# Graph phase: second set of split feature buffers with features prefetched one unit ahead; expert phase: longer lag between the two expert products

A Trainium2 kernel in raw Bass, reviewed for correctness before it was run.

## The reference

~~~python
import numpy as np
import jax
import jax.numpy as jnp
def _softmax(x, axis=-1):
    return jax.nn.softmax(x, axis=axis)
def _gelu(x):
    return jax.nn.gelu(x, approximate=True)
def _silu(x):
    return jax.nn.silu(x)
def _sigmoid(x):
    return jax.nn.sigmoid(x)
def _layernorm(x, axis=-1, eps=1e-05):
    m = jnp.mean(x, axis=axis, keepdims=True)
    v = jnp.var(x, axis=axis, keepdims=True)
    return (x - m) / jnp.sqrt(v + eps)
def _scatter_add(tgt, idx, src, axis=0):
    return tgt.at[idx].add(src)
def _segment_sum(src, seg, n):
    return jax.ops.segment_sum(src, seg, n)
kernel_name = 'mk_adj_ffn_d1_adj_r2_8a59fe'
def setup_inputs(seed: int=0):
    np.random.seed(seed)
    _w = jnp.asarray
    def _rec_inputs():
        import jax
        import jax.numpy as jnp
        _gk = jax.random.key(seed)
        x = 7.22e-05 + 1 * jax.random.normal(jax.random.fold_in(_gk, 1), (8, 2048, 128), jnp.float32)
        _w = (1.0 + jnp.arange(2048, dtype=jnp.float32)) ** (-0.5)
        _w = _w / _w.mean()
        _pij = jnp.clip(0.00390625 * _w[:, None] * _w[None, :], 0.0, 1.0)
        _a = jax.random.uniform(jax.random.fold_in(_gk, 2), (2048, 2048)) < _pij
        _a = jnp.logical_or(_a, jnp.swapaxes(_a, -1, -2))
        _a = jnp.logical_or(_a, jnp.eye(2048, dtype=bool))
        _af = _a.astype(jnp.float32)
        _af = _af * jax.random.uniform(jax.random.fold_in(_gk, 3), (2048, 2048), jnp.float32, 0.05, 0.119748)
        adj = _af
        return (x, adj)
    x, adj = _rec_inputs()
    def _L0_gnn_setup():
        import jax, jax.numpy as jnp
        import numpy as np
        B, N, F_IN, F_OUT = (8, 2048, 128, 128)
        key = jax.random.key(seed)
        k1, k2, k3 = jax.random.split(key, 3)
        H = jax.random.normal(k1, (B, N, F_IN), dtype=jnp.float32)
        W = jax.random.normal(k2, (F_IN, F_OUT), dtype=jnp.float32) * (1.0 / np.sqrt(F_IN))
        A = jax.random.normal(k3, (N, N), dtype=jnp.float32) * (1.414 * np.sqrt(2.0 / (N + N)))
        return {'H': H, 'W': W, 'A': A}
    _L0_gnn_all = _L0_gnn_setup()
    _L0_gnn_in = {k: v for k, v in _L0_gnn_all.items() if k in ('W',)}
    del _L0_gnn_all
    def _L0_ffn_setup():
        import jax, jax.numpy as jnp
        import numpy as np
        NUM_EXPERTS = 8
        TOP_K = 2
        B, S, D = (8, 4096, 128)
        def _moe(tokens, router_w, w1, b1, w2, b2):
            N = tokens.shape[0]
            E = router_w.shape[0]
            logits = tokens.astype(jnp.float32) @ router_w.astype(jnp.float32).T
            probs = jax.nn.softmax(logits, axis=-1)
            rw, re = jax.lax.top_k(probs, TOP_K)
            if TOP_K > 1:
                rw = rw / jnp.maximum(rw.sum(-1, keepdims=True), 1e-12)
            rw = rw.astype(tokens.dtype)
            combine = jnp.zeros((N, E), tokens.dtype).at[jnp.arange(N)[:, None], re].set(rw)
            out = tokens
            for e in range(E):
                h = jax.nn.gelu(tokens @ w1[e] + b1[e], approximate=False)
                y = h @ w2[e] + b2[e]
                out = out + combine[:, e:e + 1] * y
            return out
        key = jax.random.key(seed)
        ks = jax.random.split(key, 4)
        scale = 1.0 / np.sqrt(D).astype(np.float32)
        return {'input_embeddings': jax.random.normal(ks[0], (B, S, D), jnp.float32), 'router_w': jax.random.normal(ks[1], (NUM_EXPERTS, D), jnp.float32) * scale, 'w1': jax.random.normal(ks[2], (NUM_EXPERTS, D, D), jnp.float32) * scale, 'b1': jnp.zeros((NUM_EXPERTS, D), jnp.float32), 'w2': jax.random.normal(ks[3], (NUM_EXPERTS, D, D), jnp.float32) * scale, 'b2': jnp.zeros((NUM_EXPERTS, D), jnp.float32)}
    _L0_ffn_all = _L0_ffn_setup()
    _L0_ffn_in = {k: v for k, v in _L0_ffn_all.items() if k in ('router_w', 'w1', 'b1', 'w2', 'b2')}
    del _L0_ffn_all
    return {'x': x, 'adj': adj, 'L0_gnn_W': _L0_gnn_in['W'], 'L0_ffn_router_w': _L0_ffn_in['router_w'], 'L0_ffn_w1': _L0_ffn_in['w1'], 'L0_ffn_b1': _L0_ffn_in['b1'], 'L0_ffn_w2': _L0_ffn_in['w2'], 'L0_ffn_b2': _L0_ffn_in['b2']}
def reference(x, adj, L0_gnn_W, L0_ffn_router_w, L0_ffn_w1, L0_ffn_b1, L0_ffn_w2, L0_ffn_b2):
    import jax
    import jax.numpy as jnp
    def _L0_gnn_ref(H, W, A):
        import jax, jax.numpy as jnp
        import numpy as np
        B, N, F_IN, F_OUT = (8, 2048, 128, 128)
        HW = jnp.einsum('bnf,fo->bno', H, W)
        A_norm = jax.nn.relu((A + A.T) * 0.5)
        D = jnp.sum(A_norm, axis=1)
        D_safe = jnp.where(D > 0, D, 1.0)
        d_inv_sqrt = jnp.where(D > 0, D_safe ** (-0.5), 0.0)
        DAD = d_inv_sqrt[:, None] * A_norm * d_inv_sqrt[None, :]
        L_norm = jnp.eye(N, dtype=H.dtype) - DAD
        out = jnp.einsum('nm,bmo->bno', L_norm, HW)
        return jax.nn.relu(out)
    def _L0_ffn_ref(input_embeddings, router_w, w1, b1, w2, b2):
        import jax, jax.numpy as jnp
        import numpy as np
        NUM_EXPERTS = 8
        TOP_K = 2
        B, S, D = (8, 4096, 128)
        def _moe(tokens, router_w, w1, b1, w2, b2):
            N = tokens.shape[0]
            E = router_w.shape[0]
            logits = tokens.astype(jnp.float32) @ router_w.astype(jnp.float32).T
            probs = jax.nn.softmax(logits, axis=-1)
            rw, re = jax.lax.top_k(probs, TOP_K)
            if TOP_K > 1:
                rw = rw / jnp.maximum(rw.sum(-1, keepdims=True), 1e-12)
            rw = rw.astype(tokens.dtype)
            combine = jnp.zeros((N, E), tokens.dtype).at[jnp.arange(N)[:, None], re].set(rw)
            out = tokens
            for e in range(E):
                h = jax.nn.gelu(tokens @ w1[e] + b1[e], approximate=False)
                y = h @ w2[e] + b2[e]
                out = out + combine[:, e:e + 1] * y
            return out
        b, s, d = input_embeddings.shape
        tokens = input_embeddings.reshape(b * s, d)
        return _moe(tokens, router_w, w1, b1, w2, b2).reshape(b, s, d)
    x = x + _L0_gnn_ref(_layernorm(x, axis=-1), L0_gnn_W, adj)
    x = x + _L0_ffn_ref(_layernorm(x, axis=-1), L0_ffn_router_w, L0_ffn_w1, L0_ffn_b1, L0_ffn_w2, L0_ffn_b2)
    return x
_drawn_inputs = setup_inputs
def setup_inputs(seed=0):
    import zlib
    import numpy as np
    out = dict(_drawn_inputs(seed))
    spreads = {'L0_ffn_b1': (0.0, 0.354), 'L0_ffn_b2': (0.0, 0.1)}
    factors = {}
    for name, (base, spread) in spreads.items():
        noise = np.random.default_rng([zlib.crc32(name.encode()), seed]).standard_normal(out[name].shape)
        drawn = base * np.exp(spread * noise) if base else spread * noise
        out[name] = jnp.asarray(drawn.astype(out[name].dtype))
    for name, factor in factors.items():
        out[name] = (out[name] * factor).astype(out[name].dtype)
    return out
~~~

## The kernel before

This version passed the check below.

Parts that the change does not touch are left out, as marked.

~~~python
import concourse.bass as bass
from concourse import mybir
from contextlib import ExitStack
FP32 = mybir.dt.float32
FP32R = mybir.dt.float32r
U32 = mybir.dt.uint32
ALU = mybir.AluOpType
ACT = mybir.ActivationFunctionType
AX = mybir.AxisListType
P = 128
class Plan:
    pass
def gnn_moe_kernel(nc, x, adj, gnn_w, router_w, w1, b1, w2, b2, out):
    B, N, D = x.shape
    E = router_w.shape[0]
    MB = N // P
    CW = 512
    NC = N // CW
    Q = CW // P
    U = NC * B
    PAIRS = B // 2
    v = Plan()
# ... lines 23 to 26 left out
    v.s_dram = nc.dram_tensor("s_scratch", (NC, P, MB, CW), FP32, kind="Internal").ap()
    v.xn_dram = nc.dram_tensor("xn_scratch", (B, P, MB, D), FP32, kind="Internal").ap()
    v.z_dram = nc.dram_tensor("z_scratch", (U, P, 2, CW), FP32, kind="Internal").ap()
    v.c_dram = nc.dram_tensor("c_scratch", (U, 2 * E, CW), FP32, kind="Internal").ap()
    v.res_dram = nc.dram_tensor("res_scratch", (U, P, CW), FP32, kind="Internal").ap()
    ctx = ExitStack()
    with ctx:
# ... lines 34 to 44 left out
        def sem(name):
            return ctx.enter_context(nc.semaphore(name))
        v.banks = [ctx.enter_context(nc.psum_tensor(f"bank{i}", [P, 512], FP32)) for i in range(8)]
        v.ident = sb("ident", [P, P], FP32)
        v.ones = sb("ones", [P, P], FP32)
        v.neg_half = sb("neg_half", [P, MB], FP32)
        v.iota_e = sb("iota_e", [P, Q, E], FP32)
        v.gnn_w_sb = sb("gnn_w_sb", [P, P], FP32)
        v.rwt_sb = sb("rwt_sb", [P, E], FP32)
        v.b1_sb = sb("b1_sb", [P, E], FP32)
        v.d_row = sb("d_row", [P, N], FP32)
        v.d_col = sb("d_col", [P, 2 * MB], FP32)
        base = cursor[0]
        at = [base]
        v.low = [sb(f"low{i}", [P, N], FP32, at) for i in range(3)]
        v.up = [sb(f"up{i}", [P, MB - 1, P], FP32, at) for i in range(3)]
        v.total = [sb(f"total{i}", [P, CW], FP32, at) for i in range(4)]
        v.s_low = [sb(f"s_low{i}", [P, N], FP32, at) for i in range(2)]
        v.s_up = [sb(f"s_up{i}", [P, MB - 1, P], FP32, at) for i in range(2)]
        v.deg_low = sb("deg_low", [P, MB, NC], FP32, at)
        v.deg_up = sb("deg_up", [P, MB, MB], FP32, at)
        v.deg_parts = sb("deg_parts", [P, 2, MB], FP32, at)
        v.deg = sb("deg", [P, MB], FP32, at)
        v.deg_pos = sb("deg_pos", [P, MB], FP32, at)
        v.deg_safe = sb("deg_safe", [P, MB], FP32, at)
        v.deg_root = sb("deg_root", [P, MB], FP32, at)
        v.d_inv = sb("d_inv", [P, MB], FP32, at)
        v.diag_d = sb("diag_d", [P, Q, P], FP32, at)
        v.x_in = [sb(f"x_in{i}", [P, MB, P], FP32, at) for i in range(2)]
        v.xn_out = [sb(f"xn_out{i}", [P, MB, P], FP32, at) for i in range(2)]
        v.stats0 = sb("stats0", [P, MB, 6], FP32, at)
        v.mv0 = [sb(f"mv0{i}", [P, MB, 2], FP32, at) for i in range(2)]
        v.var_eps0 = sb("var_eps0", [P, MB], FP32, at)
        v.rstd0 = sb("rstd0", [P, MB], FP32, at)
        assert at[0] <= limit, at
        at = [base]
        v.l_hi = [sb(f"l_hi{i}", [P, MB, CW], FP32R, at) for i in range(2)]
        v.l_lo = [sb(f"l_lo{i}", [P, MB, CW], FP32R, at) for i in range(2)]
        v.s_st = sb("s_st", [P, Q, CW], FP32, at)
        v.xn_in = [sb(f"xn_in{i}", [P, MB // 2, P], FP32, at) for i in range(2)]
        v.x_hi = [sb(f"x_hi{i}", [P, MB // 2, P], FP32R, at) for i in range(2)]
        v.x_lo = [sb(f"x_lo{i}", [P, MB // 2, P], FP32R, at) for i in range(2)]
        v.x_res = sb("x_res", [P, Q, P], FP32, at)
        v.y_t = sb("y_t", [P, CW], FP32, at)
        v.x1 = sb("x1", [P, Q, P], FP32, at)
        v.z = sb("z", [P, Q, P], FP32, at)
        v.res = sb("res", [P, Q, P], FP32, at)
        v.z_t = sb("z_t", [P, CW], FP32, at)
        v.z_hl = sb("z_hl", [P, 2, CW], FP32R, at)
        v.stats = sb("stats", [P, Q, 6], FP32, at)
        v.mv = sb("mv", [P, Q, 2], FP32, at)
        v.var_eps = sb("var_eps", [P, Q], FP32, at)
        v.rstd = sb("rstd", [P, Q], FP32, at)
        v.logits = sb("logits", [P, Q, E], FP32, at)
        v.top_val = sb("top_val", [P, Q, 8], FP32, at)
        v.top_idx = sb("top_idx", [P, Q, 8], U32, at)
        v.top_idx_f = sb("top_idx_f", [P, Q, 2], FP32, at)
        v.shifted = sb("shifted", [P, Q, E], FP32, at)
        v.expo = sb("expo", [P, Q, E], FP32, at)
        v.is_1st = sb("is_1st", [P, Q, E], FP32, at)
        v.is_2nd = sb("is_2nd", [P, Q, E], FP32, at)
        v.is_top = sb("is_top", [P, Q, E], FP32, at)
        v.picked = sb("picked", [P, Q, E], FP32, at)
        v.sum_all = sb("sum_all", [P, Q], FP32, at)
        v.sum_top = sb("sum_top", [P, Q], FP32, at)
        v.guarded = sb("guarded", [P, Q], FP32, at)
        v.inv_top = sb("inv_top", [P, Q], FP32, at)
        v.gate = sb("gate", [P, Q, E], FP32, at)
        v.gate_hl = sb("gate_hl", [P, Q, 2 * E], FP32, at)
        v.gate_t = sb("gate_t", [2 * E, CW], FP32, at)
        assert at[0] <= limit, at
        at = [base]
        v.w_raw = sb("w_raw", [P, 2, E, P], FP32, at)
        v.b2_raw = sb("b2_raw", [P, P], FP32, at)
        v.pick_raw = sb("pick_raw", [P, E, P], FP32, at)
        v.w1_hi = sb("w1_hi", [P, E, P], FP32R, at)
        v.w1_lo = sb("w1_lo", [P, E, P], FP32R, at)
        v.w2_hi = sb("w2_hi", [P, E, P], FP32R, at)
        v.w2_lo = sb("w2_lo", [P, E, P], FP32R, at)
        v.b2_hi = sb("b2_hi", [P, P], FP32R, at)
        v.b2_lo = sb("b2_lo", [P, P], FP32R, at)
# ... lines 126 to 130 left out
        R = v.R = 4
# ... lines 132 to 141 left out
def build_setup(nc, sem, v):
    B, N, D, E, MB, CW, NC, Q = v.B, v.N, v.D, v.E, v.MB, v.CW, v.NC, v.Q
# ... lines 144 to 174 left out
    LNB = 4
    with nc.Block() as block:
# ... lines 177 to 198 left out
        @block.gpsimd
        def _(pool):
            pool.memset(ident[:, :], 0.0).then_inc(consts_made, 1)
            pool.memset(ones[:, :], 1.0).then_inc(consts_made, 1)
            pool.memset(v.neg_half[:, :], -0.5).then_inc(consts_made, 1)
            for e in range(E):
                pool.memset(v.iota_e[:, :, e:e + 1], float(e)).then_inc(consts_made, 1)
            pool.wait_ge(consts_made, 3 + E)
            pool.affine_select(out=ident[:, :], in_=ident[:, :], compare_op=ALU.not_equal, fill=1.0,
                               base=0, pattern=[[-1, P]], channel_multiplier=1).then_inc(consts_made, 1)
            pool.wait_ge(deg_ready, 6)
            pool.tensor_tensor(out=v.deg_root[:, :], in0=v.deg_safe[:, :], in1=v.neg_half[:, :],
                               op=ALU.pow).then_inc(root_ready, 1)
            with pool.Fori(0, B) as b:
                pool.wait_ge(ln_var, b + 1)
                pool.tensor_tensor(out=v.rstd0[:, :], in0=v.var_eps0[:, :], in1=v.neg_half[:, :],
                                   op=ALU.pow).then_inc(ln_rstd, 1)
        @block.scalar
        def _(act):
# ... lines 218 to 248 left out
            for c in range(NC):
                act.wait_ge(d_spread, c + 1)
                act.activation(v.d_row[:, c * CW:(c + 1) * CW], v.banks[4 + c % 2][:, :], ACT.Copy).then_inc(d_row_ready, 1)
            for s in range(2):
                act.wait_ge(low_out[s], 16 * sum(1 + (kk % Q != Q - 1 and kk >= Q) for kk in range(s, MB, 2)))
# ... lines 254 to 278 left out
        def _(dve):
# ... lines 280 to 311 left out
            dve.wait_ge(deg_ready, 7)
            for half in range(2):
                dve.tensor_scalar(v.d_col[:, half * MB:(half + 1) * MB], v.d_inv[:, :], -0.5, None, ALU.mult).then_inc(deg_ready, 1)
            for c in range(NC):
                if c:
# ... lines 317 to 320 left out
            def normalise(h, s):
# ... lines 322 to 332 left out
                for m in range(MB):
                    last = dve.tensor_scalar(v.xn_out[s][:, m, :], v.x_in[s][:, m, :], v.mv0[0][:, m, 0:1],
                                             v.rstd0[:, m:m + 1], ALU.subtract, ALU.mult)
                last.then_inc(xn_made, 1)
            for s in range(2):
# ... lines 338 to 342 left out
def wait(eng, semaphore, n):
    if not isinstance(n, int) or n > 0:
        eng.wait_ge(semaphore, n)
def build_graph(nc, sem, v):
    B, E, MB, CW, NC, Q, U, PAIRS = v.B, v.E, v.MB, v.CW, v.NC, v.Q, v.U, v.PAIRS
    ident = v.ident
    HB = MB // 2
    acc = [v.banks[0], v.banks[1]]
    ps_w, ps_z, ps_r, ps_c = v.banks[2], v.banks[3], v.banks[4], v.banks[5]
    xn_loaded = [sem(f"xn_loaded{i}") for i in range(2)]
    x_hi_done = sem("x_hi_done")
    x_lo_done = sem("x_lo_done")
    half_used = sem("half_used")
    s_loaded = sem("s_loaded")
    l_scaled = sem("l_scaled")
# ... lines 358 to 380 left out
    gate_turned = sem("gate_turned")
    gate_copied = sem("gate_copied")
    res_stored = sem("res_stored")
    z_stored = sem("z_stored")
    gate_stored = sem("gate_stored")
    gate_step = sem("gate_step")
    ROUTE_STEPS = 8
    def over_units(eng, body):
        for c in range(NC):
            for s in range(2):
                body(c, 0, s, B * c + s, False)
            end = PAIRS - (c == NC - 1)
            with eng.Fori(1, end) as p:
                for s in range(2):
                    body(c, p, s, 2 * p + (B * c + s), False)
        for s in range(2):
            body(NC - 1, PAIRS - 1, s, U - 2 + s, s == 1)
    with nc.Block() as block:
        @block.sync
        def _(sp):
            def load_s(c, r):
                first = (r + c) % NC * Q
                wait(sp, l_lo_done, NC * c + r)
                sp.dma_start(v.s_st[:, :, :], v.s_dram[c][:, first:first + Q, :]).then_inc(s_loaded, 16)
            def load_x(c, b, u, half):
                wait(sp, x_lo_done, 2 * u + half - 1)
                for i in range(2):
                    g = (c + 2 * half + i) % NC
                    sp.dma_start(v.xn_in[half][:, i * Q:(i + 1) * Q, :],
                                 v.xn_dram[b, :, g * Q:(g + 1) * Q, :]
                                 ).then_inc(xn_loaded[half], 16)
            load_s(0, 0)
            load_x(0, 0, 0, 0)
            load_s(0, 1)
            load_s(0, 2)
            load_x(0, 0, 0, 1)
            load_s(0, 3)
            for c, b in ((c, b) for c in range(NC) for b in range(B)):
                u = B * c + b
                if u:
                    load_x(c, b, u, 0)
                    load_x(c, b, u, 1)
                wait(sp, x1_done, u)
                sp.dma_start(v.x_res[:, :, :],
                             v.x[b, c * CW:(c + 1) * CW, :].rearrange("(q p) f -> p q f", p=P)
                             ).then_inc(x_res_in, 16)
                if b % 2 == 0 and c + 1 < NC:
                    load_s(c + 1, b // 2)
        @block.tensor
        def _(pe):
            def propagate(c, s, u, half, blocks):
                for i in blocks:
                    r = half * HB + i
                    xh, xl = v.x_hi[half][:, i, :], v.x_lo[half][:, i, :]
                    lh, ll = v.l_hi[c % 2][:, r, :], v.l_lo[c % 2][:, r, :]
                    pe.matmul(acc[s][:, :], xh, lh, start=(r == 0), stop=False)
                    pe.matmul(acc[s][:, :], xh, ll, start=False, stop=False)
                    last = pe.matmul(acc[s][:, :], xl, lh, start=False, stop=(r == MB - 1))
                if blocks[-1] == HB - 1:
                    last.then_inc(half_used, 1)
            def project(u):
                pe.wait_ge(acc_copied, u + 1)
                wait(pe, x1_done, u)
                for q in range(Q):
                    last = pe.matmul(ps_w[:, q * P:(q + 1) * P], v.y_t[:, q * P:(q + 1) * P], v.gnn_w_sb[:, :],
                                     start=True, stop=True)
                last.then_inc(w_done, 1)
            def turn_z(u):
                pe.wait_ge(z_done, u + 1)
                for q in range(Q):
                    last = pe.transpose(ps_z[:, q * P:(q + 1) * P], v.z[:, q, :], ident[:, :])
                last.then_inc(zt_done, 1)
            def route(u):
                pe.wait_ge(z_t_done, u + 1)
                wait(pe, logits_copied, u)
                for q in range(Q):
                    last = pe.matmul(ps_r[:, q * E:(q + 1) * E], v.z_t[:, q * P:(q + 1) * P], v.rwt_sb[:, :],
                                     start=True, stop=True)
                last.then_inc(logits_done, 1)
            def turn_gate(u):
                pe.wait_ge(gate_done, u + 1)
                wait(pe, gate_copied, u)
                for q in range(Q):
                    last = pe.transpose(ps_c[0:2 * E, q * P:(q + 1) * P], v.gate_hl[:, q, :], ident[:, :])
                last.then_inc(gate_turned, 1)
            def body(c, p, s, u, last):
                known = isinstance(u, int)
                if known and u == 0:
                    pe.wait_ge(l_lo_done, 1)
                elif known and s == 0 and p == 0:
                    pe.wait_ge(l_lo_done, NC * (c + 1))
                pe.wait_ge(x_lo_done, 2 * u + 1)
                wait(pe, acc_copied, u - 1)
                propagate(c, s, u, 0, range(0, Q))
                if not (known and u < 2):
                    turn_gate(u - 2)
                if not (known and u < 1):
                    project(u - 1)
                if known and u == 0:
                    pe.wait_ge(l_lo_done, 2)
                propagate(c, s, u, 0, range(Q, HB))
                pe.wait_ge(x_lo_done, 2 * u + 2)
                if known and u == 0:
                    pe.wait_ge(l_lo_done, 3)
                propagate(c, s, u, 1, range(0, Q))
                if not (known and u < 1):
                    turn_z(u - 1)
                if known and u == 0:
                    pe.wait_ge(l_lo_done, 4)
                propagate(c, s, u, 1, range(Q, HB))
                if not (known and u < 1):
                    route(u - 1)
            over_units(pe, body)
            turn_gate(U - 2)
            project(U - 1)
            turn_z(U - 1)
            route(U - 1)
            turn_gate(U - 1)
        @block.scalar
        def _(act):
            def l_high(c, r):
                act.wait_ge(l_made, NC * c + r + 1)
                if c >= 2:
                    act.wait_ge(half_used, 2 * B * (c - 1))
                act.activation(v.l_hi[c % 2][:, bass.ds(r * Q, Q), :], v.s_st[:, :, :], ACT.Copy).then_inc(l_hi_done, 1)
            def x_high(u, half, s):
                act.wait_ge(xn_loaded[half], 32 * u + 32)
                wait(act, half_used, 2 * u + half - 1)
                act.activation(v.x_hi[half][:, :, :], v.xn_in[half][:, :, :], ACT.Copy).then_inc(x_hi_done, 1)
            def copy_acc(u, s):
                act.wait_ge(half_used, 2 * u + 2)
                wait(act, w_done, u)
                act.activation(v.y_t[:, :], acc[s][:, :], ACT.Copy).then_inc(acc_copied, 1)
            def copy_z(u):
                act.wait_ge(zt_done, u + 1)
                wait(act, logits_done, u)
                wait(act, z_lo_done, u)
                act.activation(v.z_t[:, :], ps_z[:, :], ACT.Copy).then_inc(z_t_done, 1)
                wait(act, z_stored, 16 * u)
                act.wait_ge(z_t_done, u + 1)
                act.activation(v.z_hl[:, 0, :], v.z_t[:, :], ACT.Copy).then_inc(z_hi_done, 1)
            def copy_gate(u):
                act.wait_ge(gate_turned, u + 1)
                wait(act, gate_stored, 16 * u)
                act.activation(v.gate_t[:, :], ps_c[0:2 * E, :], ACT.Copy).then_inc(gate_copied, 1)
                act.wait_ge(gate_copied, u + 1)
                act.dma_start(v.c_dram[bass.ds(u, 1)].rearrange("a e n -> (a e) n"), v.gate_t[:, :]).then_inc(gate_stored, 16)
            def store_z(u):
                act.wait_ge(res_done, u + 1)
                act.dma_start(v.res_dram[bass.ds(u, 1)].rearrange("a p n -> (a p) n"),
                              v.res[:, :, :].rearrange("p q f -> p (q f)")).then_inc(res_stored, 16)
                act.wait_ge(z_hi_done, u + 1)
                act.wait_ge(z_lo_done, u + 1)
                act.dma_start(v.z_dram[bass.ds(u, 1)].rearrange("a p h n -> (a p) h n"),
                              v.z_hl[:, :, :].bitcast(FP32)).then_inc(z_stored, 16)
            def exps(u):
                act.wait_ge(shift_done, u + 1)
                act.activation(v.expo[:, :, :], v.shifted[:, :, :], ACT.Exp).then_inc(exp_done, 1)
            l_high(0, 0)
            x_high(0, 0, 0)
            l_high(0, 1)
            l_high(0, 2)
            def body(c, p, s, u, last):
                known = isinstance(u, int)
                x_high(u, 1, s)
                if known and u == 0:
                    l_high(0, 3)
                if not (known and u < 2):
                    exps(u - 2)
                if not (known and u < 2):
                    copy_gate(u - 2)
                if s == 1 and c + 1 < NC:
                    l_high(c + 1, p)
                if not (known and u < 1):
                    copy_z(u - 1)
                if not last:
                    x_high(u + 1, 0, 1 - s)
                if not (known and u < 1):
                    store_z(u - 1)
                copy_acc(u, s)
            over_units(act, body)
            exps(U - 2)
            copy_gate(U - 2)
            copy_z(U - 1)
            store_z(U - 1)
            exps(U - 1)
            copy_gate(U - 1)
            act.wait_ge(gate_stored, 16 * U)
            act.wait_ge(res_stored, 16 * U)
            act.wait_ge(z_stored, 16 * U)
        @block.gpsimd
        def _(pool):
            def l_low(c, r):
                pool.wait_ge(l_hi_done, NC * c + r + 1)
                pool.tensor_tensor(out=v.l_lo[c % 2][:, bass.ds(r * Q, Q), :], in0=v.s_st[:, :, :],
                                   in1=v.l_hi[c % 2][:, bass.ds(r * Q, Q), :].bitcast(FP32),
                                   op=ALU.subtract).then_inc(l_lo_done, 1)
            def x_low(u, half):
                pool.wait_ge(x_hi_done, 2 * u + half + 1)
                pool.tensor_tensor(out=v.x_lo[half][:, :, :], in0=v.xn_in[half][:, :, :],
                                   in1=v.x_hi[half][:, :, :].bitcast(FP32), op=ALU.subtract).then_inc(x_lo_done, 1)
            def rstds(u):
                pool.wait_ge(var_done, u + 1)
                pool.tensor_tensor(out=v.rstd[:, :], in0=v.var_eps[:, :], in1=v.neg_half[:, 0:Q],
                                   op=ALU.pow).then_inc(rstd_done, 1)
            l_low(0, 0)
            x_low(0, 0)
            l_low(0, 1)
            l_low(0, 2)
            def body(c, p, s, u, last):
                known = isinstance(u, int)
                x_low(u, 1)
                if known and u == 0:
                    l_low(0, 3)
                if not (known and u < 1):
                    rstds(u - 1)
                if s == 1 and c + 1 < NC:
                    l_low(c + 1, p)
                if not last:
                    x_low(u + 1, 0)
            over_units(pool, body)
            rstds(U - 1)
        @block.vector
        def _(dve):
            def make_l(c, r):
                dve.wait_ge(s_loaded, 16 * (NC * c + r + 1))
                diagonal = isinstance(r, int) and r == 0
                for j in range(Q):
                    last = dve.scalar_tensor_tensor(
                        out=v.s_st[:, j, :], in0=v.s_st[:, j, :], scalar=v.d_col[:, bass.ds((r + c) * Q + j, 1)],
                        in1=v.d_row[:, c * CW:(c + 1) * CW], op0=ALU.mult, op1=ALU.mult)
                if diagonal:
                    last.then_inc(l_scaled, 1)
                    dve.wait_ge(l_scaled, c + 1)
                    for j in range(Q):
                        part = v.s_st[:, j, j * P:(j + 1) * P]
                        last = dve.tensor_tensor(out=part, in0=part, in1=ident[:, :], op=ALU.add)
                last.then_inc(l_made, 1)
            def mid(u):
                dve.wait_ge(w_done, u + 1)
                dve.wait_ge(x_res_in, 16 * u + 16)
                wait(dve, res_done, u)
                dve.scalar_tensor_tensor(out=v.x1[:, :, :].rearrange("p q f -> p (q f)"), in0=ps_w[:, :], scalar=0.0,
                                         in1=v.x_res[:, :, :].rearrange("p q f -> p (q f)"),
                                         op0=ALU.max, op1=ALU.add).then_inc(x1_done, 1)
                dve.wait_ge(x1_done, u + 1)
                for q in range(Q):
                    last = dve.bn_stats(out=v.stats[:, q, :], in_=v.x1[:, q, :])
                dve.drain()
                for q in range(Q):
                    last = dve.bn_aggr(out=v.mv[:, q, :], in_=v.stats[:, q, :])
                last.then_inc(mv_done, 1)
                dve.wait_ge(mv_done, u + 1)
                dve.tensor_scalar(v.var_eps[:, :], v.mv[:, :, 1], v.EPS, None, ALU.add).then_inc(var_done, 1)
                dve.wait_ge(rstd_done, u + 1)
                wait(dve, zt_done, u)
                for q in range(Q):
                    last = dve.tensor_scalar(v.z[:, q, :], v.x1[:, q, :], v.mv[:, q, 0:1], v.rstd[:, q:q + 1],
                                             ALU.subtract, ALU.mult)
                last.then_inc(z_done, 1)
                dve.wait_ge(z_done, u + 1)
                wait(dve, res_stored, 16 * u)
                dve.tensor_tensor(out=v.res[:, :, :], in0=v.x1[:, :, :], in1=v.z[:, :, :], op=ALU.add).then_inc(res_done, 1)
            def z_low(u):
                dve.wait_ge(z_hi_done, u + 1)
                dve.tensor_tensor(out=v.z_hl[:, 1, :], in0=v.z_t[:, :], in1=v.z_hl[:, 0, :].bitcast(FP32),
                                  op=ALU.subtract).then_inc(z_lo_done, 1)
            def gates_first(u):
                dve.wait_ge(logits_done, u + 1)
# ... lines 650 to 659 left out
                dve.tensor_tensor(out=v.shifted[:, :, :], in0=logits[:, :, :], in1=v.top_val[:, :, 0:1].to_broadcast([P, Q, E]),
                                  op=ALU.subtract).then_inc(shift_done, 1)
            def gates_second(u):
                first = ROUTE_STEPS * u
# ... lines 664 to 681 left out
                dve.scalar_tensor_tensor(out=v.guarded[:, :], in0=v.sum_all[:, :], scalar=1e-12, in1=v.sum_top[:, :],
                                         op0=ALU.mult, op1=ALU.max).then_inc(route_step, 1)
                dve.wait_ge(route_step, first + 7)
                dve.reciprocal(v.inv_top[:, :], v.guarded[:, :]).then_inc(route_step, 1)
                dve.wait_ge(route_step, first + 8)
                dve.tensor_tensor(out=v.gate[:, :, :], in0=v.picked[:, :, :],
                                  in1=v.inv_top[:, :, None].to_broadcast([P, Q, E]), op=ALU.mult).then_inc(gate_step, 1)
                dve.wait_ge(gate_step, 2 * u + 1)
                wait(dve, gate_turned, u)
                dve.tensor_copy(v.gate_hl[:, :, 0:E].bitcast(FP32R), v.gate[:, :, :]).then_inc(gate_step, 1)
                dve.wait_ge(gate_step, 2 * u + 2)
                dve.tensor_tensor(out=v.gate_hl[:, :, E:2 * E].bitcast(FP32R), in0=v.gate[:, :, :],
                                  in1=v.gate_hl[:, :, 0:E], op=ALU.subtract).then_inc(gate_done, 1)
            for r in range(NC):
                make_l(0, r)
            def body(c, p, s, u, last):
                known = isinstance(u, int)
                if not (known and u < 2):
                    gates_second(u - 2)
                if not (known and u < 1):
                    mid(u - 1)
                    z_low(u - 1)
                if s == 0 and c + 1 < NC:
                    make_l(c + 1, p)
                if not (known and u < 1):
                    gates_first(u - 1)
            over_units(dve, body)
            gates_second(U - 2)
            mid(U - 1)
            z_low(U - 1)
            gates_first(U - 1)
            gates_second(U - 1)
def build_experts(nc, sem, v):
    B, E, CW, NC, Q, U, PAIRS, R = v.B, v.E, v.CW, v.NC, v.Q, v.U, v.PAIRS, v.R
    T = E * U
    ps_h = [v.banks[0], v.banks[1]]
    ps_g = [v.banks[2], v.banks[3]]
    ps_o = [v.banks[4], v.banks[5]]
    ps_t = v.banks[6]
    LAG = 2
    consts_made = sem("e_consts_made")
    weights_in = [sem(f"weights_in{i}") for i in range(2)]
    b2_in = sem("b2_in")
    w_hi_made = sem("w_hi_made")
    w_lo_made = sem("w_lo_made")
    c_cleared = sem("c_cleared")
    z_in = [sem(f"z_in{i}") for i in range(2)]
    c_in = [sem(f"c_in{i}") for i in range(2)]
    r_in = [sem(f"r_in{i}") for i in range(2)]
    h_done = sem("h_done")
    g_done = sem("g_done")
    gelu_done = sem("gelu_done")
    gated_done = sem("gated_done")
    hi_done = sem("hi_done")
    lo_done = sem("lo_done")
    o_done = sem("o_done")
    ot_copied = sem("ot_copied")
    o_turned = sem("o_turned")
    fin_done = sem("fin_done")
    stored = [sem(f"stored{i}") for i in range(2)]
    def over_units(eng, body):
        for s in range(2):
            body(0, s, s)
        with eng.Fori(1, U // 2) as h:
            for s in range(2):
                body(h, s, 2 * h + s)
    with nc.Block() as block:
        @block.sync
        def _(sp):
            sp.dma_start(v.w_raw[:, 0, :, :], v.w1.rearrange("e d h -> d e h")).then_inc(weights_in[0], 16)
            sp.dma_start(v.w_raw[:, 1, :, :], v.w2.rearrange("e h d -> h e d")).then_inc(weights_in[1], 16)
            sp.wait_ge(consts_made, 3)
            for half in range(2):
                sp.dma_start(v.b2_raw[half * E:(half + 1) * E, :], v.b2).then_inc(b2_in, 16)
            sp.wait_ge(c_cleared, 2)
            def body(h, s, u):
                if not isinstance(u, int):
                    u = sp.snap(u)
                wait(sp, h_done, E * (u - 1) if isinstance(u, int) else E * u - E)
                sp.dma_start(v.z_e[s][:, :, :].bitcast(FP32),
                             v.z_dram[bass.ds(u, 1)].rearrange("a p h n -> (a p) h n")).then_inc(z_in[s], 16)
                wait(sp, o_done, E * (u - 1) - E + 1 if isinstance(u, int) else E * u - 2 * E + 1)
                wait(sp, g_done, E * (u - 1) if isinstance(u, int) else E * u - E)
                sp.dma_start(v.c_e[s][0:2 * E, :].bitcast(FP32),
                             v.c_dram[bass.ds(u, 1)].rearrange("a e n -> (a e) n")).then_inc(c_in[s], 16)
# ... lines 767 to 770 left out
        @block.gpsimd
        def _(pool):
            pool.memset(v.pick_raw[:, :, :], 0.0).then_inc(consts_made, 1)
            pool.memset(v.c_zero[:, :], 0.0).then_inc(consts_made, 1)
            pool.memset(v.b2_raw[:, :], 0.0).then_inc(consts_made, 1)
            for half in range(2):
                pool.wait_ge(consts_made, 3 + half)
                pool.affine_select(out=v.pick_raw[:, :, :], in_=v.pick_raw[:, :, :], compare_op=ALU.not_equal,
                                   fill=1.0, base=-half * E, pattern=[[-1, E], [0, P]],
                                   channel_multiplier=1).then_inc(consts_made, 1)
            def store(h, s, u):
                pool.wait_ge(fin_done, u + 1)
                if isinstance(u, int):
                    b, n = u % B, u // B * CW
                else:
                    b, n = u & (B - 1), (u // B) * CW
                rows = v.out[bass.ds(b, 1)][:, bass.ds(n, CW), :]
                pool.dma_start(rows.rearrange("a (q p) f -> p (a q) f", p=P),
                               v.fin[s][:, :].rearrange("p (q f) -> p q f", f=P)).then_inc(stored[s], 16)
            over_units(pool, store)
            for s in range(2):
                pool.wait_ge(stored[s], 16 * (U // 2))
        @block.tensor
        def _(pe):
# ... lines 795 to 825 left out
            def body(h, s, u):
                known = isinstance(u, int)
                for e in range(E):
                    up_product(s, u, e)
                    if e >= LAG:
                        down_product(s, u, e - LAG)
                    elif not (known and u == 0):
                        down_product(1 - s, u - 1, E + e - LAG)
                    if e == 4 and not (known and u == 0):
                        turn_out(u - 1)
            over_units(pe, body)
            for e in range(E - LAG, E):
                down_product(1, U - 1, e)
            turn_out(U - 1)
        @block.scalar
        def _(act):
            for i, half in enumerate((v.w1_hi, v.w2_hi)):
                act.wait_ge(weights_in[i], 16)
                act.activation(half[:, :, :], v.w_raw[:, i, :, :], ACT.Copy).then_inc(w_hi_made, 1)
            act.wait_ge(b2_in, 32)
            act.activation(v.b2_hi[:, :], v.b2_raw[:, :], ACT.Copy).then_inc(w_hi_made, 1)
            act.wait_ge(consts_made, 5)
            act.activation(v.pick[:, :, :], v.pick_raw[:, :, :], ACT.Copy).then_inc(w_hi_made, 1)
            def gelu(u, e):
                t = E * u + e
# ... lines 851 to 854 left out
            def high(u, e):
                t = E * u + e
                act.wait_ge(gated_done, t + 1)
                wait(act, o_done, t - R + 1)
                act.activation(v.g_hi[e % R][:, :], v.gated[e % R][:, :], ACT.Copy).then_inc(hi_done, 1)
            def copy_out(u, s):
                act.wait_ge(o_done, E * u + E)
                wait(act, o_turned, u)
                act.activation(v.o_t[:, :], ps_o[s][:, :], ACT.Copy).then_inc(ot_copied, 1)
            def body(h, s, u):
                known = isinstance(u, int)
                for e in range(E):
                    gelu(u, e)
                    if e >= 1:
                        high(u, e - 1)
                    elif not (known and u == 0):
                        high(u - 1, E - 1)
                    if e == 3 and not (known and u == 0):
                        copy_out(u - 1, 1 - s)
            over_units(act, body)
# ... lines 875 to 877 left out
        def _(dve):
# ... lines 879 to 881 left out
            for i, (hi, lo) in enumerate(((v.w1_hi, v.w1_lo), (v.w2_hi, v.w2_lo))):
                dve.wait_ge(w_hi_made, i + 1)
                dve.tensor_tensor(out=lo[:, :, :], in0=v.w_raw[:, i, :, :], in1=hi[:, :, :].bitcast(FP32),
                                  op=ALU.subtract).then_inc(w_lo_made, 1)
            dve.wait_ge(w_hi_made, 3)
            dve.tensor_tensor(out=v.b2_lo[:, :], in0=v.b2_raw[:, :], in1=v.b2_hi[:, :].bitcast(FP32),
                              op=ALU.subtract).then_inc(w_lo_made, 1)
            def scale(u, e):
                t = E * u + e
# ... lines 891 to 895 left out
            def low(u, e):
                dve.wait_ge(hi_done, E * u + e + 1)
                dve.tensor_tensor(out=v.g_lo[e % R][:, :], in0=v.gated[e % R][:, :],
                                  in1=v.g_hi[e % R][:, :].bitcast(FP32), op=ALU.subtract).then_inc(lo_done, 1)
            def finish(u, s):
                dve.wait_ge(o_turned, u + 1)
# ... lines 902 to 904 left out
            def body(h, s, u):
                known = isinstance(u, int)
                for e in range(E):
                    scale(u, e)
                    if e >= 1:
                        low(u, e - 1)
                    elif not (known and u == 0):
                        low(u - 1, E - 1)
                    if e == 6 and not (known and u == 0):
                        finish(u - 1, 1 - s)
            over_units(dve, body)
            low(U - 1, E - 1)
            finish(U - 1, 1)
_INS = ["x", "adj", "L0_gnn_W", "L0_ffn_router_w", "L0_ffn_w1", "L0_ffn_b1", "L0_ffn_w2", "L0_ffn_b2"]
def kernel(**inputs):
# ... lines 920 to 924 left out
    for name in _INS:
        a = np.ascontiguousarray(inputs[name])
        arrays[f"in_{name}"] = a
        args.append(nc.dram_tensor(f"in_{name}", a.shape, mybir.dt.from_np(a.dtype), kind="ExternalInput").ap())
    args.append(nc.dram_tensor("out", inputs["x"].shape, FP32, kind="ExternalOutput").ap())
# ... lines 930 to 933 left out
~~~

## The change

The change takes preparation of the split feature operands off the TensorE critical path in the graph phase. `x_hi` and `x_lo` grow from two to four buffers, indexed `2 * s + half`, so both halves of unit u+1 can be loaded, rounded on ScalarE and differenced on GpSimd while unit u is still multiplying. The load, ScalarE and GpSimd sequences are re-ordered to run one whole unit ahead. In the expert phase, `LAG` goes from 2 to 3, so each down product has one more up product in front of it to hide the gelu, scale and split chain.

~~~diff
--- before.py
+++ after.py
@@ -81,10 +81,10 @@
         v.l_hi = [sb(f"l_hi{i}", [P, MB, CW], FP32R, at) for i in range(2)]
         v.l_lo = [sb(f"l_lo{i}", [P, MB, CW], FP32R, at) for i in range(2)]
         v.s_st = sb("s_st", [P, Q, CW], FP32, at)
         v.xn_in = [sb(f"xn_in{i}", [P, MB // 2, P], FP32, at) for i in range(2)]
-        v.x_hi = [sb(f"x_hi{i}", [P, MB // 2, P], FP32R, at) for i in range(2)]
-        v.x_lo = [sb(f"x_lo{i}", [P, MB // 2, P], FP32R, at) for i in range(2)]
+        v.x_hi = [sb(f"x_hi{i}", [P, MB // 2, P], FP32R, at) for i in range(4)]
+        v.x_lo = [sb(f"x_lo{i}", [P, MB // 2, P], FP32R, at) for i in range(4)]
         v.x_res = sb("x_res", [P, Q, P], FP32, at)
         v.y_t = sb("y_t", [P, CW], FP32, at)
         v.x1 = sb("x1", [P, Q, P], FP32, at)
         v.z = sb("z", [P, Q, P], FP32, at)
@@ -416,11 +416,11 @@
             load_x(0, 0, 0, 1)
             load_s(0, 3)
             for c, b in ((c, b) for c in range(NC) for b in range(B)):
                 u = B * c + b
-                if u:
-                    load_x(c, b, u, 0)
-                    load_x(c, b, u, 1)
+                if u + 1 < U:
+                    for half in range(2):
+                        load_x((u + 1) // B, (u + 1) % B, u + 1, half)
                 wait(sp, x1_done, u)
                 sp.dma_start(v.x_res[:, :, :],
                              v.x[b, c * CW:(c + 1) * CW, :].rearrange("(q p) f -> p q f", p=P)
                              ).then_inc(x_res_in, 16)
@@ -430,9 +430,9 @@
         def _(pe):
             def propagate(c, s, u, half, blocks):
                 for i in blocks:
                     r = half * HB + i
-                    xh, xl = v.x_hi[half][:, i, :], v.x_lo[half][:, i, :]
+                    xh, xl = v.x_hi[2 * s + half][:, i, :], v.x_lo[2 * s + half][:, i, :]
                     lh, ll = v.l_hi[c % 2][:, r, :], v.l_lo[c % 2][:, r, :]
                     pe.matmul(acc[s][:, :], xh, lh, start=(r == 0), stop=False)
                     pe.matmul(acc[s][:, :], xh, ll, start=False, stop=False)
                     last = pe.matmul(acc[s][:, :], xl, lh, start=False, stop=(r == MB - 1))
@@ -504,10 +504,10 @@
                     act.wait_ge(half_used, 2 * B * (c - 1))
                 act.activation(v.l_hi[c % 2][:, bass.ds(r * Q, Q), :], v.s_st[:, :, :], ACT.Copy).then_inc(l_hi_done, 1)
             def x_high(u, half, s):
                 act.wait_ge(xn_loaded[half], 32 * u + 32)
-                wait(act, half_used, 2 * u + half - 1)
-                act.activation(v.x_hi[half][:, :, :], v.xn_in[half][:, :, :], ACT.Copy).then_inc(x_hi_done, 1)
+                wait(act, half_used, 2 * u + half - 3)
+                act.activation(v.x_hi[2 * s + half][:, :, :], v.xn_in[half][:, :, :], ACT.Copy).then_inc(x_hi_done, 1)
             def copy_acc(u, s):
                 act.wait_ge(half_used, 2 * u + 2)
                 wait(act, w_done, u)
                 act.activation(v.y_t[:, :], acc[s][:, :], ACT.Copy).then_inc(acc_copied, 1)
@@ -538,25 +538,25 @@
                 act.activation(v.expo[:, :, :], v.shifted[:, :, :], ACT.Exp).then_inc(exp_done, 1)
             l_high(0, 0)
             x_high(0, 0, 0)
             l_high(0, 1)
+            x_high(0, 1, 0)
             l_high(0, 2)
+            l_high(0, 3)
             def body(c, p, s, u, last):
                 known = isinstance(u, int)
-                x_high(u, 1, s)
-                if known and u == 0:
-                    l_high(0, 3)
+                if not last:
+                    x_high(u + 1, 0, 1 - s)
                 if not (known and u < 2):
                     exps(u - 2)
+                if not last:
+                    x_high(u + 1, 1, 1 - s)
                 if not (known and u < 2):
                     copy_gate(u - 2)
                 if s == 1 and c + 1 < NC:
                     l_high(c + 1, p)
                 if not (known and u < 1):
                     copy_z(u - 1)
-                if not last:
-                    x_high(u + 1, 0, 1 - s)
-                if not (known and u < 1):
                     store_z(u - 1)
                 copy_acc(u, s)
             over_units(act, body)
             exps(U - 2)
@@ -574,31 +574,31 @@
                 pool.wait_ge(l_hi_done, NC * c + r + 1)
                 pool.tensor_tensor(out=v.l_lo[c % 2][:, bass.ds(r * Q, Q), :], in0=v.s_st[:, :, :],
                                    in1=v.l_hi[c % 2][:, bass.ds(r * Q, Q), :].bitcast(FP32),
                                    op=ALU.subtract).then_inc(l_lo_done, 1)
-            def x_low(u, half):
+            def x_low(u, half, s):
                 pool.wait_ge(x_hi_done, 2 * u + half + 1)
-                pool.tensor_tensor(out=v.x_lo[half][:, :, :], in0=v.xn_in[half][:, :, :],
-                                   in1=v.x_hi[half][:, :, :].bitcast(FP32), op=ALU.subtract).then_inc(x_lo_done, 1)
+                pool.tensor_tensor(out=v.x_lo[2 * s + half][:, :, :], in0=v.xn_in[half][:, :, :],
+                                   in1=v.x_hi[2 * s + half][:, :, :].bitcast(FP32), op=ALU.subtract).then_inc(x_lo_done, 1)
             def rstds(u):
                 pool.wait_ge(var_done, u + 1)
                 pool.tensor_tensor(out=v.rstd[:, :], in0=v.var_eps[:, :], in1=v.neg_half[:, 0:Q],
                                    op=ALU.pow).then_inc(rstd_done, 1)
             l_low(0, 0)
-            x_low(0, 0)
+            x_low(0, 0, 0)
             l_low(0, 1)
+            x_low(0, 1, 0)
             l_low(0, 2)
+            l_low(0, 3)
             def body(c, p, s, u, last):
-                known = isinstance(u, int)
-                x_low(u, 1)
-                if known and u == 0:
-                    l_low(0, 3)
-                if not (known and u < 1):
+                if not last:
+                    x_low(u + 1, 0, 1 - s)
+                if not (isinstance(u, int) and u < 1):
                     rstds(u - 1)
+                if not last:
+                    x_low(u + 1, 1, 1 - s)
                 if s == 1 and c + 1 < NC:
                     l_low(c + 1, p)
-                if not last:
-                    x_low(u + 1, 0)
             over_units(pool, body)
             rstds(U - 1)
         @block.vector
         def _(dve):
@@ -717,9 +717,9 @@
     ps_h = [v.banks[0], v.banks[1]]
     ps_g = [v.banks[2], v.banks[3]]
     ps_o = [v.banks[4], v.banks[5]]
     ps_t = v.banks[6]
-    LAG = 2
+    LAG = 3
     consts_made = sem("e_consts_made")
     weights_in = [sem(f"weights_in{i}") for i in range(2)]
     b2_in = sem("b2_in")
     w_hi_made = sem("w_hi_made")
~~~

## The check

The check is the build for the chip, then a run in the instruction-level simulator with its race detector on. The run must end, and the outputs must be finite and agree with the reference within bounds. The ways it can end:

A. it passes
B. a data race: two accesses to the same memory (SBUF, PSUM or DRAM) that nothing orders, a PSUM bank conflict among them
C. a semaphore race: a wait that different increments can meet, or an increment or clear that is not ordered with a wait and can change what the wait sees
D. deadlock or hang: instructions wait on each other for ever, whether the build finds the cycle, the simulator stops, or the run times out
E. NaN or inf turns up in an output or on the way
F. wrong values: finite, but they differ from the reference by more than the check allows
G. a read of memory that was never written or still holds another tile's data, or an access out of bounds
H. the build refuses the kernel: no space, an operand or instruction that the hardware rules do not allow, or a check of the builder such as low-precision accumulation
I. the chip stops the program with an error

## The review, before the run

**SBUF space.** Four buffers of `[P, MB // 2, P]` fp32 are added at 4096 B each, 16384 B per partition in all.
- Graph phase after the change: `l_hi`/`l_lo` 131072, `s_st` 8192, `xn_in` 8192, `x_hi`/`x_lo` 32768, the six 2 KiB tiles 12288, `z_hl` 4096, `gate_t` 2048, small tiles about 1.8 KiB. That is 200448.
- The constants before `base` add 10112, giving about 210560. The Trainium skill's SBUF page puts usable space at about 208 KiB, so roughly 2 KiB is left.
- `limit` is defined in lines not shown. If it were 192 KiB, `assert at[0] <= limit` would fire. This place deserves the least trust.

**`x_hi`/`x_lo` reuse.** Buffer `2 * s + half` was last read by `propagate` of unit u-2. `half_used` reaches 2(u-2)+half+1 = 2u+half-3 there, exactly `wait(act, half_used, 2 * u + half - 3)`.
- The first real wait is `x_high(2, 0)`, for 1.
- GpSimd's write to `x_lo` follows through `x_hi_done`.
- GpSimd's old read of `x_hi` is ordered through `x_lo_done`, then PE, then `half_used`.

**Parity.** Unit u has s = u % 2 because B*c is even. Producers pass `1 - s` for u+1, and PE reads with its own s. These agree.

**`xn_in` reuse.** `load_x(u, half)` waits for `x_lo_done` of 2u+half-1, the count after `x_low(u-1, half)`. Both readers are finished by then.
- Only one pair of DMAs per `xn_loaded[half]` is in flight, so 32u+32 cannot be met by other increments.

**Counts.** ScalarE and GpSimd both run (0,0), (0,1), then (u+1,0), (u+1,1), so 2u+half+1 still names the right item. The `last` flag and `u + 1 < U` both stop at unit 31, so there are 64 items on each side.

**Start-up.** `load_x(0,0,0,1)` sits behind `load_s(0,2)`, which needs `l_lo_done` of 2.
- GpSimd reaches 2 with `l_low(0,1)`, before its `x_low(0,1,0)`. ScalarE performs `l_high(0,1)` before `x_high(0,1,0)`.
- After that, `l_low(0,2)` releases `load_s(0,3)`. There is no cycle.

**Steady state at unit v.**
- SP's loads need only `x_low(v, ·)` from GpSimd's previous body. They come before SP's own wait on `x1_done`.
- `x_high(v+1,0)` then lets `exps(v-2)` run. That frees `gates_second`, then `turn_gate`, `project` and `mid`.
- `rstds(v-1)` sits behind only `x_low(v+1,0)`. `x_low(v+1,1)` needs `x_high(v+1,1)`, which follows `exps(v-2)` and waits on nothing later in the unit.
- `load_s(c+1, p)` needs `l_low` from the previous GpSimd body and follows `mid(v-1)`, which DVE runs before `make_l`. No cycle here either.

**`l_hi`/`l_lo` reuse.** The explicit `half_used` wait of `2 * B * (c - 1)` in `l_high` still guards both, because `l_low` follows `l_hi_done`.

**PSUM in the graph phase.** The waits on `acc_copied`, `x1_done`, `gate_copied` and `logits_copied` are untouched. Merging `copy_z` and `store_z` under one `if` changes no order between them.

**`LAG = 3` against R = 4.** `high(t)` waits for `o_done` of t-3, which is down product t-4. PE issues that straight after up product t-1, so it is already ahead. `low(t)` is ordered behind `high(t)`, so `g_lo` is safe too.
- Unit u-1's last down product is issued at e = 2 of unit u. `copy_out` at ScalarE's e = 3 and `turn_out` at PE's e = 4 come after it.
- `ps_o` alternates by unit, and `turn_out(u-2)` has waited for the copy before that bank restarts.
- The tail `range(E - LAG, E)` covers 5 to 7.
- The `c_e` reload wait, `o_done` of E(u-2)+1, names the first down product of unit u-2 whatever the lag. The bodies of the two products are not shown, but nothing visible encodes a lag of 2.

**Numerics and initialisation.** Operands, products and accumulation order are the same. Every new buffer is written before PE's `x_lo_done` wait releases its read.

A 82%, B 3%, C 2%, D 4%, E 0.5%, F 1.5%, G 1%, H 5.5%, I 0.5%

Forecast: A.

## The result

The version passed the check.

## An earlier try

An earlier version of this change deadlocked:

~~~text
DeadlockException: Deadlock detected!
simulate(): machine quiescent with 8 timeline(s) still parked — deadlock:
  core 0 I-1487: parked on SemWait { wait: SyncWait { sync_type: semaphore, id: 143, ant_name: Some("x1_done"), wait_mode: sem_ge_imm, wait_value: Some(2), wait_reg: None }, receive_overhead_ns: 0 }
  core 0 I-1892: parked on SemWait { wait: SyncWait { sync_type: semaphore, id: 159, ant_name: Some("gate_done"), wait_mode: sem_ge_reg, wait_value: None, wait_reg: Some("PE_tmp_1875") }, receive_overhead_ns: 12 }
  core 0 I-4086: parked on SemWait { wait: SyncWait { sync_type: semaphore, id: 132, ant_name: Some("x_hi_done"), wait_mode: sem_ge_reg, wait_value: None, wait_reg: Some("Pool_tmp_4083") }, receive_overhead_ns: 35 }
  core 0 I-4088: parked on DeviceAcquire { device: Engine { engine: Pool, component: WAIT_STAGE }, role: OTHER, parts: DeviceParts { mask: 65535, mode: 0 } }
  core 0 I-4090: parked on DeviceAcquire { device: Engine { engine: Pool, component: WAIT_STAGE }, role: OTHER, parts: DeviceParts { mask: 65535, mode: 0 } }
[cut]
~~~

From that version to this one:

~~~diff
--- before.py
+++ after.py
@@ -411,21 +411,21 @@
                                  ).then_inc(xn_loaded[half], 16)
             load_s(0, 0)
             load_x(0, 0, 0, 0)
             load_s(0, 1)
             load_s(0, 2)
             load_x(0, 0, 0, 1)
             load_s(0, 3)
             for c, b in ((c, b) for c in range(NC) for b in range(B)):
                 u = B * c + b
-                if u:
-                    load_x(c, b, u, 0)
-                    load_x(c, b, u, 1)
+                if u + 1 < U:
+                    for half in range(2):
+                        load_x((u + 1) // B, (u + 1) % B, u + 1, half)
                 wait(sp, x1_done, u)
                 sp.dma_start(v.x_res[:, :, :],
                              v.x[b, c * CW:(c + 1) * CW, :].rearrange("(q p) f -> p q f", p=P)
                              ).then_inc(x_res_in, 16)
                 if b % 2 == 0 and c + 1 < NC:
                     load_s(c + 1, b // 2)
         @block.tensor
         def _(pe):
             def propagate(c, s, u, half, blocks):
~~~

## Which parts matter

Each of these was run through the same check:

- the change without its part at lines 85 to 86 (from `v.x_hi = [sb(f"x_hi{i}", [P, MB // 2, P], FP32R, at) for i in range(2)`) of the kernel before: was refused by the build ("IndexError: list index out of range /   line 493, in _: over_units(pe, body) /   line 391, in over_units: body(c, 0, s, B * c + s, False)")
- the change without its part at lines 508 to 509 (from `wait(act, half_used, 2 * u + half - 1)`) of the kernel before: read memory that it had not written, or went out of bounds ("RuntimeError: Attempt to read data for sbuf tensor x_hi2_99 (id: 56) accessed memory that's uninitialized")

## Why

**SP load order: the riskiest place, settled by the earlier try.** The two versions differ only in which unit SP loads at the head of its loop. The earlier one loaded x for unit u itself. It stopped with SP parked on `x1_done` at 2, which is iteration u = 2, so x for unit 3 had not been issued.

The order in code on each engine at u = 2, the first `Fori` trip with s = 0, is as follows.
- ScalarE: `x_high(3, 0)` comes first, then `exps(0)`.
- PE: `turn_gate(0)` comes before `project(1)`.
- DVE: `gates_second(0)` comes before `mid(1)`.
- SP: `wait(sp, x1_done, 2)` comes before iteration 3, which loads x for unit 3.

The waits then close a ring.
- `x_high(3, 0)` needs the load that SP issues only after `x1_done` reaches 2.
- `x1_done` reaches 2 in `mid(1)`, which needs `w_done` 2 from `project(1)`, behind `turn_gate(0)`.
- `turn_gate(0)` needs `gate_done` from `gates_second(0)`, which needs the exponentials of `exps(0)`. That last wait falls in lines left out.
- `exps(0)` stands behind `x_high(3, 0)`.

The printed parks agree. PE waits on `gate_done` by register, and Pool waits on `x_hi_done`, which `x_low(3, 0)` needs at 7. The ScalarE and DVE parks are cut off.

**Why the new order holds.** At iteration 2 SP now runs `load_x` for unit 3 before it waits on `x1_done`. Those loads wait for `x_lo_done` 5 and 6, which `x_low(2, 0)` and `x_low(2, 1)` give in Pool's body for unit 1. `rstds(0)` stands between those two. It waits only on `var_done` from `mid(0)`, whose `x_res` load SP issued in iteration 0.

**Buffer reuse.** Buffer `2 * s + half` was last read by unit u-2, after which `half_used` is 2u+half-3, the number in `wait(act, half_used, 2 * u + half - 3)`. That wait has a second guard. `copy_acc(u - 2)` waits for `half_used` 2u-2 earlier on the same engine, which covers both halves of unit u-2.

A looser number would therefore be harmless here, but the old one would not. If `- 1` had stayed, `x_high(u + 1, 0)` would need the first half of unit u. PE increments for that half only after `turn_gate(u - 2)`, which needs `exps(u - 2)`, and that stands behind `x_high(u + 1, 0)`. That slip would deadlock (not run).

**Indices.** Without the four-buffer allocation the build failed with "IndexError: list index out of range". Without the `x_high` part, the check stopped on unwritten `x_hi2_99`. Index 2 is s = 1, half = 0. PE's read waits for `x_lo_done`, so its first reader is `x_low(1, 0, 1)` on Pool. That part holds the wait and the index together, so the run proves the index, not the wait.

**`xn_in` keeps two buffers.** `wait(sp, x_lo_done, 2 * u + half - 1)` is met once Pool has finished unit u-1's half. Pool reads after ScalarE, through `x_hi_done`.

**`LAG = 3`.** `wait(act, o_done, t - R + 1)` protects the four-deep `g_hi` ring. `low` follows `hi_done`, so `g_lo` is covered too. The last down product of a unit falls at e = 2 of the next, before `copy_out` at e = 3 and `turn_out` at e = 4.

**What is not settled.** No run isolates `LAG`, the `- 3`, or the new ScalarE and Pool order. The bodies of the two products, `limit` and part of `gates_second` are left out.

## On a chip

The pass shows neither that the prefetch and the longer lag save time nor how much; no timing is printed. By count, the graph phase fills about 205.6 KiB per partition, and the Trainium skill's page "SBUF — State Buffer" gives about 208 KiB usable on trn2. The `limit` that guards this is in lines left out, though the build accepted the layout.

## The review in hindsight

The forecast was right. The deciding step was "They come before SP's own wait on `x1_done`", followed by the chain from `x_high(v+1,0)` through `exps(v-2)` to `turn_gate`, `project` and `mid`. That is the ring on which the earlier try deadlocked, and the review checked the order that opens it here.

The review gave least trust to the SBUF limit, which was fair because its line is not shown, and 4% to a deadlock, below the 5.5% for a refused build. It closed the steady state without saying that moving SP's load by one unit would close the cycle, although ScalarE's body now starts with `x_high(u + 1, 0, 1 - s)`, which makes that order critical.

It also gave the `half_used` wait as what protects the buffers, and its count is right. It did not mention that `copy_acc` already waits for at least as high a count on ScalarE, nor that the old `- 1` would have deadlocked.

## What to carry to other kernels

When a consumer is moved one unit ahead, check whether each producer that feeds it, the DMA issue loop included, must move by the same unit, and what each load now stands behind in its own queue. Write out one steady-state trip per engine in code order and follow every wait to the instruction that ends it; the earlier try shows that correct counts do not save a load issued after a wait that depends on it. When buffers are multiplied, change allocation, writer, second writer and reader together: leaving out the allocation broke the build, and leaving out the writer's part left a buffer unwritten.
